# A change to a kernel

A Trainium2 kernel in raw Bass. Each change is traced through the code before it is run; then its result is given, and at the end why.

## The inputs

From the reference program:

~~~python
kernel_name = 'mk_hybrid_d1_jaxref_r8_a42d21'
~~~

The reference program's inputs, by name, type and shape:

~~~text
L0_attn_a_u: float32 [16, 256, 128]
L0_attn_a_W_in: float32 [548, 128]
L0_attn_a_conv_w: float32 [288, 1, 4]
L0_attn_a_conv_b: float32 [288]
L0_attn_a_dt_bias: float32 [4]
L0_attn_a_A_log: float32 [4]
L0_attn_a_D: float32 [4]
L0_attn_a_norm_w: float32 [256]
L0_attn_a_W_out: float32 [128, 256]
L0_attn_b_Win: float32 [512, 128]
L0_attn_b_A_log: float32 [256, 16]
L0_attn_b_WB: float32 [16, 128]
L0_attn_b_WC: float32 [16, 128]
L0_attn_b_Wdt: float32 [256, 128]
L0_attn_b_bdt: float32 [256]
L0_attn_b_dt_bias: float32 [256]
L0_attn_b_gamma: float32 [256]
L0_attn_b_beta: float32 [256]
L0_attn_b_Wout: float32 [128, 256]
L0_ffn_wqkv: float32 [2, 128, 1536]
L0_ffn_q_scale: float32 [2, 64]
L0_ffn_k_scale: float32 [2, 64]
L0_ffn_wo: float32 [2, 512, 128]
L0_ffn_ln_g: float32 [2, 128]
L0_ffn_ln_b: float32 [2, 128]
L0_ffn_w1: float32 [2, 128, 682]
L0_ffn_b1: float32 [2, 682]
L0_ffn_w2: float32 [2, 341, 128]
L0_ffn_b2: float32 [2, 128]
~~~

## The kernel

This version passes the check below. Parts that the changes do not touch are left out, as marked.

~~~python
import numpy as np
import concourse.bass as bass
from concourse import mybir
from contextlib import ExitStack
D, SEQ, BATCH = 128, 256, 16
NT = 2 * SEQ
PAIRS = BATCH // 2
NTOK = BATCH * SEQ
HEADS, DH, WINDOW, DEPTH = 8, 64, 64, 2
INNER = HEADS * DH
HID = 341
HID_TILES = [(0, 128), (128, 128), (256, HID - 256)]
DI = 256
NS = 16
SSD_HEADS = 4
CONV = 4
MASKED = -1e30
QK_SCALE = 8.0
SS_SCALE = 2.0 ** 32
SS_FLOOR = 2.0 ** -63
LN_UNSCALE = 16 * float(np.log(2.0))
NORM_CLIP = 1e12
EPS = 1e-5
def layout(sizes):
    at, out = 0, {}
    for name, n in sizes:
        out[name] = (at, n)
        at += n
    return out, at
FIRST, N_FIRST = layout([
# ... lines 31 to 33 left out
LAYER = [("wqkv", 3 * INNER), ("wo", 4 * 128), ("w1", 2 * HID), ("w2", 3 * 128),
         ("b1", 6), ("b2", 1), ("lg", 1), ("lb", 1), ("qks", 4 * DH)]
REST, N_REST = layout(
# ... lines 37 to 40 left out
BF, N_BF = layout([("ident16", 128), ("band", 384), ("causal", 384), ("sel", 32 * 128)])
def program(nc, x_in, first_in, rest_in, bf_in, out):
    f32, bf16 = mybir.dt.float32, mybir.dt.bfloat16
    ACT, ALU, AX = mybir.ActivationFunctionType, mybir.AluOpType, mybir.AxisListType
    ctx = ExitStack()
    with ctx:
        def sb(name, shape, dt=f32):
            return ctx.enter_context(nc.sbuf_tensor(name, shape, dt))
        def sem(name):
            return ctx.enter_context(nc.semaphore(name))
        X = sb("X", [128, NTOK])
# ... lines 52 to 54 left out
        def F(name, a=0, b=None, p=128):
            at, n = FIRST[name]
            return first[0:p, at + a:at + (n if b is None else b)]
        def W(name, a=0, b=None, p0=0, p=128):
            at, n = REST[name]
            return rest[p0:p, at + a:at + (n if b is None else b)]
        def T16(name, a=0, b=None, p=128):
            at, n = BF[name]
            return tabs16[0:p, at + a:at + (n if b is None else b)]
        ARENA = 24832
        arena = sb("arena", [128, ARENA])
        used = {}
        def shared(phase, shape):
            at = used.get(phase, 0)
            n = int(np.prod(shape[1:]))
            used[phase] = at + n
            assert used[phase] <= ARENA
            a = arena[0:shape[0], at:at + n]
            if len(shape) == 3:
                a = a.rearrange("p (a b) -> p a b", a=shape[1])
            if len(shape) == 4:
                a = a.rearrange("p (a b c) -> p a b c", a=shape[1], b=shape[2])
            return a
        psum = ctx.enter_context(nc.psum_tensor("psum", [128, 8, 512], f32))
        bank = [psum[:, k, :] for k in range(8)]
        STAT = bank[7]
        XC = sb("XC", [128, NT])
        CEN = sb("CEN", [128, NT])
        LSQ = sb("LSQ", [128, NT])
        LLOG = sb("LLOG", [128, NT])
        LRS = sb("LRS", [128, NT])
        ln_in = sem("ln_in")
        ln_mean = sem("ln_mean")
        ln_cen = sem("ln_cen")
# ... lines 89 to 92 left out
        ln_out = sem("ln_out")
        def ln_pe(pe, n, src):
            pe.wait_ge(ln_in, n + 1)
            nc.tensor.matmul(STAT, F("mean128"), src, start=True, stop=True).then_inc(ln_mean, 1)
            pe.wait_ge(ln_sq, n + 1)
            nc.tensor.matmul(STAT, F("mean128"), LSQ[:, :], start=True, stop=True).then_inc(ln_var, 1)
        def ln_act(act, n):
            act.wait_ge(ln_cen, n + 1)
            nc.scalar.activation(LSQ[:, :], CEN[:, :], ACT.Square).then_inc(ln_sq, 1)
            act.wait_ge(ln_var, n + 1)
            nc.scalar.activation(LLOG[:, :], STAT, ACT.Ln, bias=eps_col[:, :]).then_inc(ln_log, 1)
            act.wait_ge(ln_log, n + 1)
            nc.scalar.activation(LRS[:, :], LLOG[:, :], ACT.Exp, scale=-0.5).then_inc(ln_rs, 1)
        def ln_dve(dve, n, src, dst):
            dve.wait_ge(ln_mean, n + 1)
            nc.vector.tensor_tensor(CEN[:, :], src, STAT, ALU.subtract).then_inc(ln_cen, 1)
            dve.wait_ge(ln_rs, n + 1)
            dve.wait_ge(ln_cen, n + 1)
            nc.vector.tensor_tensor(dst, pair(CEN), pair(LRS), ALU.mult).then_inc(ln_out, 1)
        def pair(t):
            return t[:, :].rearrange("p (b t) -> p b t", b=2)
        eps_col = sb("eps_col", [128, 1])
# ... lines 115 to 132 left out
        XN = sb("XN", [128, 2, SEQ + CONV - 1])
        ZS = shared("ssd", [128, 2, NT])
        XA = shared("ssd", [128, 2, NT])
        BA = shared("ssd", [NS, NT])
        CA = shared("ssd", [NS, NT])
        sp = sb("sp", [128, 10, 16])
        adt = sb("adt", [128, 16])
        AM = sb("AM", [128, 2, 3, 128])
        LM = shared("ssd", [128, 2, 384])
        MM = shared("ssd", [128, 2, 384])
        XT = shared("ssd", [128, 4, DI])
        Y = shared("ssd", [128, 2, NT])
        YS = shared("ssd", [128, 2, NT])
# ... lines 146 to 169 left out
        SLOTS = DEPTH * PAIRS
        R = shared("layers", [128, 2, NT])
        QKT = [shared("layers", [128, 8, NT]) for _ in range(2)]
        VT = [shared("layers", [128, 4, INNER]) for _ in range(2)]
        OT = [shared("layers", [128, 4, NT]) for _ in range(2)]
        HA = sb("HA", [128, NT])
        HF = sb("HF", [128, NT])
        HN = sb("HN", [128, NT])
        SQ = shared("layers", [128, 2, INNER])
        CQ = shared("layers", [128, 2, INNER])
        SQN = shared("layers", [128, 2, INNER])
        QK = shared("layers", [128, 2, 2 * INNER])
        SS = sb("SS", [128, 2, 16])
        SL = sb("SL", [128, 2, 16])
        SR = sb("SR", [128, 2, 16])
        SC = sb("SC", [128, 2, 16])
        NB = sb("NB", [128, 2, 2])
        LS = sb("LS", [128, 2, 2])
        RC = sb("RC", [128, 2, 2])
        P = sb("P", [128, 2, 384])
        PT = shared("layers", [128, 2, 384])
        GE = shared("layers", [128, 3, NT])
        S_BANK, P_BANK, O_BANK, D_BANK = (0, 1), (2, 3), 4, (5, 6)
# ... lines 193 to 210 left out
        f_r2 = sem("f_r2")
# ... lines 212 to 225 left out
        f_qkt = sem("f_qkt")
        class Norm:
            def __init__(self, tag):
                (self.ready, self.mean, self.cen, self.sq, self.var, self.log, self.rs, self.out) = (
                    sem(f"{tag}_{x}") for x in ("ready", "mean", "cen", "sq", "var", "log", "rs", "out"))
        inner, outer = Norm("fi"), Norm("fo")
        used["mamba"] = used["ssd"]
        XI = shared("mamba", [128, 2, NT])
        SPB = shared("mamba", [128, 4, 2, NT])
        U = shared("mamba", [128, 2, NT])
        LD = shared("mamba", [128, 2, NT])
        BR = shared("mamba", [32, 2, NT])
        BS = sb("BS", [96, NT], bf16)
        RG = shared("mamba", [128, 2, NT])
        AB = shared("mamba", [128, 2, NT])
        WU = SPB[:, 0, :, :]
        VB = SPB[:, 1, :, :]
        HS = SPB[:, 2, :, :]
        PC = SPB[:, 3, :, :]
# ... lines 245 to 275 left out
        LN_A, LN_M = 0, PAIRS
        class Slot:
            def __init__(self, eng, ph, i, j):
                self.eng, self.ph, self.i, self.j = eng, ph, i, j
                self.stream, self.layer = j % 2, j % 4 // 2
            def wait(self, semaphore, per, n, slot=0):
                const = per * (SLOTS * self.ph + self.j + slot) + n
                if isinstance(self.i, int):
                    if 4 * per * self.i + const > 0:
                        self.eng.wait_ge(semaphore, 4 * per * self.i + const)
                else:
                    assert const > 0
                    self.eng.wait_ge(semaphore, self.i * (4 * per) + const)
            def pair(self, slot):
                m = self.j + slot
                return self.i * 2 + (2 * (m // 4) + m % 2)
            def wait_pair(self, semaphore, slot):
                m = self.j + slot
                const = PAIRS * self.ph + 2 * (m // 4) + m % 2 + 1
                self.eng.wait_ge(semaphore, self.i * 2 + const)
            def turns(self):
                return self.j % 4 in (3, 0)
        def passes(eng, ph, slot):
            slot(Slot(eng, ph, 0, -1), attention=False, post=False, pre=True)
            slot(Slot(eng, ph, 0, 0), attention=True, post=False, pre=True)
            with eng.Fori(0, SLOTS // 4 - 1) as i:
                for j in range(1, 5):
                    slot(Slot(eng, ph, i, j), attention=True, post=True, pre=True)
            for j in range(1, 4):
                slot(Slot(eng, ph, SLOTS // 4 - 1, j), attention=True, post=True, pre=j < 3)
            slot(Slot(eng, ph, SLOTS // 4, 0), attention=False, post=True, pre=False)
        @block.sync
        def _(sp_):
            sp_.dma_start(first[:, :], first_in).then_inc(in_first, 16)
            sp_.dma_start(X[:, :], x_in).then_inc(in_x, 16)
            sp_.dma_start(tabs16[:, :], bf_in).then_inc(in_first, 16)
            sp_.dma_start(rest[:, :], rest_in).then_inc(in_rest, 16)
            with sp_.Fori(0, PAIRS) as i:
                sp_.wait_ge(f_x, i + (PAIRS + 1))
                sp_.dma_start(out[:, bass.ds(i * NT, NT)], X[:, bass.ds(i * NT, NT)]).then_inc(out_done, 16)
            sp_.wait_ge(out_done, 16 * PAIRS)
# ... lines 317 to 343 left out
            def layers_pool(ph):
                passes(pool, ph, pool_slot)
# ... lines 346 to 358 left out
        def _(pe):
# ... lines 360 to 391 left out
                def segsum(q):
                    seg = bank[q % 2]
                    pe.wait_ge(a_am, i * 8 + (q + 1))
                    if q >= 2:
                        pe.wait_ge(a_lm, i * 8 + (q - 1))
                    mm(seg[:, 0:384], T16("ident16"), T16("causal"), start=True, stop=False)
                    mm(seg[:, 0:128], AM[:, q % 2, 0, :], F("le"), start=False, stop=False)
                    mm(seg[:, 128:256], AM[:, q % 2, 0, :], F("ones"), start=False, stop=False)
                    mm(seg[:, 128:256], AM[:, q % 2, 2, :], F("le"), start=False, stop=False)
                    mm(seg[:, 256:384], AM[:, q % 2, 1, :], F("le"), start=False, stop=True).then_inc(a_seg, 1)
                def head_out(q):
                    b, h = divmod(q, SSD_HEADS)
                    pe.wait_ge(a_mm, i * 8 + (q + 1))
                    y = bank[2 + h // 2][64 * (h % 2):64 * (h % 2) + 64, :]
                    xh = XT[:, :, DH * h:DH * h + DH]
                    mm(y[:, SEQ * b:SEQ * b + SEQ], xh[:, 2 * b, :], MM[:, q % 2, 0:256], start=True, stop=False)
                    mm(y[:, SEQ * b + 128:SEQ * b + SEQ], xh[:, 2 * b + 1, :], MM[:, q % 2, 256:384],
                       start=False, stop=True).then_inc(a_y, 1)
# ... lines 410 to 438 left out
            def scores(k, u):
                h, b = u % HEADS, u // HEADS
                k.wait(f_exp, 16, u - 1)
                k.wait(f_qkt, 4, 2 * b + 2)
                s, rows = bank[S_BANK[u % 2]], slice(64 * (h % 2), 64 * (h % 2) + 64)
                q, key = QKT[k.stream][rows, h // 2, :], QKT[k.stream][rows, 4 + h // 2, :]
                mm(s[:, 0:384], T16("ident16"), T16("band"), start=True, stop=False)
                mm(s[:, 0:192], q[:, SEQ * b + 128:SEQ * b + 256], key[:, SEQ * b + 64:SEQ * b + 256],
                   start=False, stop=False)
                mm(s[:, 256:384], q[:, SEQ * b:SEQ * b + 128], key[:, SEQ * b:SEQ * b + 128],
                   start=False, stop=True).then_inc(f_sim, 1)
            def flip(k, u):
                k.wait(f_p, 16, u + 1)
                k.wait(f_ptd if u % 2 else f_pta, 8, u // 2)
                for c in range(3):
                    last = nc.tensor.transpose(bank[P_BANK[u % 2]][:, 128 * c:128 * c + 128],
                                               P[:, u % 2, 128 * c:128 * c + 128], F("ident"))
                last.then_inc(f_ptp, 1)
            def weigh(k, u):
                h, b = u % HEADS, u // HEADS
                k.wait(f_ptd if u % 2 else f_pta, 8, u // 2 + 1)
                if u % 2 == 0:
                    k.wait(f_oe, 8, u // 2)
                if h == 0:
                    k.wait(f_v, 4, 2 * b + 2)
                o = bank[O_BANK][64 * (h % 2):64 * (h % 2) + 64, :]
                value = VT[k.stream][:, :, DH * h:DH * h + DH]
                mm(o[:, 128:256], value[:, 2 * b + 1, :], PT[:, u % 2, 128:256], start=True, stop=False)
                mm(o[:, 128:256], value[:, 2 * b, :], PT[:, u % 2, 0:128], start=False, stop=True)
                mm(o[:, 0:128], value[:, 2 * b, :], PT[:, u % 2, 256:384], start=True, stop=True).then_inc(f_pv, 1)
            def out_projection(k):
                l = (k.j - 1) % 4 // 2
                k.wait(f_oe, 8, 8, slot=-1)
                for j in range(4):
                    last = mm(STAT, W(f"wo{l}", 128 * j, 128 * j + 128), OT[(k.j - 1) % 2][:, j, :],
                              start=j == 0, stop=j == 3)
                last.then_inc(f_at, 1)
            def inner_mean(k):
                k.wait(inner.ready, 1, 1, slot=-1)
                mm(STAT, F("mean128"), HF[:, :], start=True, stop=True).then_inc(inner.mean, 1)
            def inner_var(k):
                k.wait(inner.sq, 1, 1, slot=-1)
                mm(STAT, F("mean128"), LSQ[:, :], start=True, stop=True).then_inc(inner.var, 1)
            GATE_BANK = (D_BANK[0], D_BANK[1], 7)
            def gate_half(k):
                l = (k.j - 1) % 4 // 2
                k.wait(inner.out, 1, 1, slot=-1)
                for m, (at, size) in enumerate(HID_TILES):
                    mm(bank[GATE_BANK[m]][0:size, :], W(f"w1{l}", HID + at, HID + at + size), HN[:, :],
                       start=True, stop=True).then_inc(f_g, 1)
            def other_half(k):
                l = (k.j - 1) % 4 // 2
                for m, (at, size) in enumerate(HID_TILES):
                    k.wait(f_ge, 3, m + 1, slot=-1)
                    mm(bank[GATE_BANK[m]][0:size, :], W(f"w1{l}", at, at + size), HN[:, :],
                       start=True, stop=True).then_inc(f_a, 1)
            def down_projection(k, m):
                l = (k.j - 1) % 4 // 2
                size = HID_TILES[m][1]
                k.wait(f_ga, 3, m + 1, slot=-1)
                last = mm(bank[D_BANK[0]], W(f"w2{l}", 128 * m, 128 * m + 128, p=size), GE[0:size, m, :],
                          start=m == 0, stop=m == 2)
                if m == 2:
                    last.then_inc(f_ff, 1)
            def outer_mean(k):
                k.wait_pair(outer.ready, 1)
                k.wait(f_r2, 1, 1, slot=-1)
                mm(bank[D_BANK[0]], F("mean128"), XC[:, :], start=True, stop=True).then_inc(outer.mean, 1)
            def outer_var(k):
                k.wait_pair(outer.sq, 1)
                mm(bank[D_BANK[0]], F("mean128"), LSQ[:, :], start=True, stop=True).then_inc(outer.var, 1)
            def project(k, tt):
                l = (k.j + 1) % 4 // 2
                if tt == 0:
                    k.wait(f_h, 1, 1, slot=1)
                elif tt == 1:
                    k.wait(f_prod, 4, 1, slot=1)
                else:
                    k.wait(f_qkt, 4, tt - 1, slot=1)
                x = HA[:, 128 * tt:128 * tt + 128]
                for part in range(2):
                    last = mm(bank[D_BANK[part]], x, W(f"wqkv{l}", INNER * part, INNER * part + INNER), start=True, stop=True)
                last.then_inc(f_pj, 1)
                k.wait(f_v, 4, tt, slot=1)
                mm(STAT, x, W(f"wqkv{l}", 2 * INNER, 3 * INNER), start=True, stop=True).then_inc(f_vp, 1)
            def to_features(k, tt):
                k.wait(f_qk, 4, tt + 1, slot=1)
                if tt < 3:
                    k.wait(f_prod, 4, tt + 2, slot=1)
                else:
                    k.wait(f_qkt, 4, 3, slot=1)
                for c in range(8):
                    last = nc.tensor.transpose(bank[D_BANK[c // 4]][:, 128 * (c % 4):128 * (c % 4) + 128],
                                               QK[:, tt % 2, 128 * c:128 * c + 128], F("ident"))
                last.then_inc(f_xp, 1)
            def pe_dense(k, h, post, pre):
                if post:
                    {0: lambda: out_projection(k), 2: lambda: inner_mean(k), 4: lambda: inner_var(k),
                     6: lambda: gate_half(k), 8: lambda: other_half(k), 10: lambda: down_projection(k, 0),
                     11: lambda: down_projection(k, 1), 12: lambda: down_projection(k, 2)}.get(h, lambda: None)()
                if pre and k.turns():
                    {14: lambda: outer_mean(k), 16: lambda: outer_var(k)}.get(h, lambda: None)()
                if pre:
                    {18: lambda: project(k, 0), 20: lambda: project(k, 1), 23: lambda: to_features(k, 0),
                     24: lambda: project(k, 2), 26: lambda: to_features(k, 1), 27: lambda: project(k, 3),
                     29: lambda: to_features(k, 2), 31: lambda: to_features(k, 3)}.get(h, lambda: None)()
            def pe_slot(k, attention, post, pre):
                if attention:
                    scores(k, 0)
                for u in range(16):
                    if attention and u < 15:
                        scores(k, u + 1)
                    pe_dense(k, 2 * u, post, pre)
                    if attention:
                        flip(k, u)
                    pe_dense(k, 2 * u + 1, post, pre)
                    if attention and u >= 1:
                        weigh(k, u - 1)
                if attention:
                    weigh(k, 15)
            def layers_pe(ph):
                passes(pe, ph, pe_slot)
            layers_pe(0)
            with pe.Fori(0, PAIRS) as i:
                ln_pe(pe, i + LN_M, XC[:, :])
                pe.wait_ge(ln_out, i + (LN_M + 1))
                for k in range(2):
                    mm(bank[k][:, :], W("b_wdt", 128 * k, 128 * k + 128), HN[:, :], start=True, stop=True).then_inc(m_pr, 1)
                for k in range(4):
                    mm(bank[2 + k][:, :], W("b_win", 128 * k, 128 * k + 128), HN[:, :], start=True, stop=True).then_inc(m_pr, 1)
                mm(bank[6][0:32, :], W("b_wbc"), HN[:, :], start=True, stop=True).then_inc(m_pr, 1)
                pe.wait_ge(m_bs, i * 3 + 3)
                pe.wait_ge(m_bd, i * 2 + 2)
                pe.wait_ge(m_ev, i * 4 + 4)
                pe.wait_ge(m_u, i + 1)
                def spread(s):
                    if s >= 3:
                        pe.wait_ge(m_pc, i * 32 + (2 * s - 4))
                    mm(spread_bank[s % 3][0][:, :], T16("sel", 128 * s, 128 * s + 128, p=96), BS[:, :], start=True, stop=True)
                    mm(spread_bank[s % 3][1][:, :], T16("sel", 128 * (NS + s), 128 * (NS + s) + 128, p=96), BS[:, :],
                       start=True, stop=True).then_inc(m_bc, 1)
# ... lines 580 to 601 left out
        def _(act):
            A = nc.scalar.activation
            EXP_LN = "natural_log_exp_and_others"
# ... lines 605 to 608 left out
            with act.Fori(0, PAIRS) as i:
# ... lines 610 to 627 left out
                for q in range(8):
                    act.wait_ge(a_seg, i * 8 + (q + 1))
                    if q >= 2:
                        act.wait_ge(a_mm, i * 8 + (q - 1))
                    A(LM[:, q % 2, :], bank[q % 2][:, 0:384], ACT.Exp).then_inc(a_lm, 1)
                for k in range(2):
                    act.wait_ge(a_yg, i * 2 + (k + 1))
                    A(YS[:, k, :], Y[:, k, :], ACT.Square).then_inc(a_ysq, 1)
                act.wait_ge(a_ms, i + 1)
                A(LLOG[:, :], STAT, ACT.Ln, bias=eps_col[:, :]).then_inc(a_log, 1)
                act.wait_ge(a_log, i + 1)
                A(LRS[:, :], LLOG[:, :], ACT.Exp, scale=-0.5).then_inc(a_rs, 1)
            act.wait_ge(pre_b, 1)
            def exponentials(k, u):
                k.wait(f_nb, 16, u + 1)
                k.wait(f_ptp, 16, u - 1)
                s = bank[S_BANK[u % 2]]
                A(P[:, u % 2, 64:256], s[:, 0:192], ACT.Exp, bias=NB[:, u % 2, 0:1], accum_out=LS[:, u % 2, 0:1])
                A(P[:, u % 2, 256:384], s[:, 256:384], ACT.Exp, bias=NB[:, u % 2, 1:2],
                  accum_out=LS[:, u % 2, 1:2]).then_inc(f_exp, 1)
            def flipped_act(k, u):
                k.wait(f_ptp, 16, u + 1)
                k.wait(f_pv, 16, u - 1)
                A(PT[:, 0, :], bank[P_BANK[0]][:, 0:384], ACT.Copy).then_inc(f_pta, 1)
            def output(k, n):
                b, j = divmod(n, 4)
                k.wait(f_pv, 16, 2 * n + 2)
                A(OT[k.stream][:, j, SEQ * b:SEQ * b + SEQ], bank[O_BANK][:, 0:256], ACT.Copy).then_inc(f_oe, 1)
            def square_centred(k, norm, wait):
                wait(norm.cen)
                A(LSQ[:, :], CEN[:, :], ACT.Square).then_inc(norm.sq, 1)
            def inverse_root(k, norm, wait, src):
                wait(norm.var)
                A(LLOG[:, :], src, ACT.Ln, bias=eps_col[:, :]).then_inc(norm.log, 1)
                wait(norm.log)
                A(LRS[:, :], LLOG[:, :], ACT.Exp, scale=-0.5).then_inc(norm.rs, 1)
            def gelus(k):
                l = (k.j - 1) % 4 // 2
                for m, (at, size) in enumerate(HID_TILES):
                    k.wait(f_g, 3, m + 1, slot=-1)
                    A(GE[0:size, m, :], bank[(D_BANK[0], D_BANK[1], 7)[m]][0:size, :], ACT.Gelu,
                      bias=b1f[0:size, l, 3 + m:4 + m]).then_inc(f_ge, 1)
                nc.scalar.preload_act_table_set(EXP_LN)
            def squares(k, tt):
                k.wait(f_pj, 4, tt + 1, slot=1)
                k.wait(f_ss, 4, tt, slot=1)
                A(SQ[:, :, :], qk_bank, ACT.Square).then_inc(f_sq, 1)
            def values(k, tt):
                k.wait(f_vp, 4, tt + 1, slot=1)
                A(VT[(k.j + 1) % 2][:, tt, :], STAT, ACT.Copy).then_inc(f_v, 1)
            def norms(k, tt):
                k.wait(f_ss, 4, tt + 1, slot=1)
                A(SL[:, tt % 2, :], SS[:, tt % 2, :], ACT.Ln, bias=floor_col[:, :], scale=SS_SCALE).then_inc(f_sl, 1)
                k.wait(f_sl, 4, tt + 1, slot=1)
                A(SR[:, tt % 2, :], SL[:, tt % 2, :], ACT.Exp, bias=unscale_col[:, :], scale=-0.5).then_inc(f_sr, 1)
            def features(k, tt):
                k.wait(f_xp, 4, tt + 1, slot=1)
                A(QKT[(k.j + 1) % 2][:, :, 128 * tt:128 * tt + 128], qk_bank.rearrange("p a (c t) -> p (a c) t", t=128),
                  ACT.Copy).then_inc(f_qkt, 1)
            def act_dense(k, h, post, pre):
                if post:
                    inner_at = lambda s: k.wait(s, 1, 1, slot=-1)
                    {3: lambda: square_centred(k, inner, inner_at), 5: lambda: inverse_root(k, inner, inner_at, STAT),
                     7: lambda: gelus(k)}.get(h, lambda: None)()
                if pre and k.turns():
                    outer_at = lambda s: k.wait_pair(s, 1)
                    {15: lambda: square_centred(k, outer, outer_at),
                     17: lambda: inverse_root(k, outer, outer_at, bank[D_BANK[0]])}.get(h, lambda: None)()
                if pre:
                    {19: lambda: (squares(k, 0), values(k, 0)), 20: lambda: norms(k, 0),
                     21: lambda: (squares(k, 1), values(k, 1)), 22: lambda: norms(k, 1), 24: lambda: features(k, 0),
                     25: lambda: (squares(k, 2), values(k, 2)), 26: lambda: norms(k, 2), 27: lambda: features(k, 1),
                     28: lambda: (squares(k, 3), values(k, 3)), 29: lambda: norms(k, 3), 30: lambda: features(k, 2),
                     31: lambda: features(k, 3)}.get(h, lambda: None)()
            def act_slot(k, attention, post, pre):
                if attention:
                    exponentials(k, 0)
                for u in range(16):
                    if attention and u < 15:
                        exponentials(k, u + 1)
                    act_dense(k, 2 * u, post, pre)
                    if attention and u % 2 == 0:
                        flipped_act(k, u)
                        if u >= 2:
                            output(k, u // 2 - 1)
                    act_dense(k, 2 * u + 1, post, pre)
                if attention:
                    output(k, 7)
            def layers_act(ph):
                nc.scalar.preload_act_table_set(EXP_LN)
                passes(act, ph, act_slot)
            layers_act(0)
            with act.Fori(0, PAIRS) as i:
                nc.scalar.preload_act_table_set(EXP_LN)
                ln_act(act, i + LN_M)
                for k in range(2):
                    act.wait_ge(m_pr, i * 7 + (k + 1))
                    A(SPB[:, 0, k, :], bank[k][:, :], ACT.Abs, bias=dt_bias_b[:, k:k + 1]).then_inc(m_a1, 1)
                act.wait_ge(m_a1, i * 2 + 2)
                A(SPB[:, 1, :, :], SPB[:, 0, :, :], ACT.Exp, scale=-1.0).then_inc(m_a2, 1)
                act.wait_ge(m_d, i * 8 + 1)
                A(SPB[:, 3, :, :], SPB[:, 2, :, :], ACT.Ln).then_inc(m_a3, 1)
                for k in range(2):
                    act.wait_ge(m_pr, i * 7 + (k + 3))
# ... lines 732 to 738 left out
                act.wait_ge(m_d, i * 8 + 8)
                A(LD[:, :, :], SPB[:, 3, :, :], ACT.Ln).then_inc(m_ld, 1)
                for k in range(2):
                    act.wait_ge(m_pr, i * 7 + (k + 5))
# ... lines 743 to 764 left out
        def _(dve):
            v = nc.vector
            TT, TS, STT = v.tensor_tensor, v.tensor_scalar, v.scalar_tensor_tensor
# ... lines 768 to 852 left out
            TS(sg_bias[:, :], W("b_alog"), -1.0, float(np.log(2.0)), ALU.mult, ALU.add)
            TS(th_bias[:, :], W("b_alog"), -0.5, float(0.5 * np.log(2.0)), ALU.mult, ALU.add).then_inc(pre_b, 1)
            dve.wait_ge(pre_b, 1)
            dve.wait_ge(a_x, PAIRS)
            def shifted(src, dst, done):
                v.tensor_copy(dst[0:64, :], src[0:64, :])
                v.tensor_copy(dst[64:128, :].rearrange("p (b t) -> p b t", b=2)[:, :, 1:],
                              src[64:128, :].rearrange("p (b t) -> p b t", b=2)[:, :, 0:SEQ - 1]).then_inc(done, 1)
            def maxima(k, u):
                k.wait(f_sim, 16, u + 1)
                k.wait(f_exp, 16, u - 1)
                v.reduce_max(NB[:, u % 2, :], bank[S_BANK[u % 2]][:, 0:384].rearrange("p (k s) -> p k s", k=2), AX.X,
                             negate=True).then_inc(f_nb, 1)
            def probabilities(k, u):
                k.wait(f_exp, 16, u + 1)
                v.reciprocal(RC[:, u % 2, :], LS[:, u % 2, :]).then_inc(f_rc, 1)
                k.wait(f_rc, 16, u + 1)
                TS(P[:, u % 2, 64:256], P[:, u % 2, 64:256], RC[:, u % 2, 0:1], None, ALU.mult)
                TS(P[:, u % 2, 256:384], P[:, u % 2, 256:384], RC[:, u % 2, 1:2], None, ALU.mult).then_inc(f_p, 1)
            def flipped_dve(k, u):
                k.wait(f_ptp, 16, u + 1)
                k.wait(f_pv, 16, u - 1)
                v.tensor_copy(PT[:, 1, :], bank[P_BANK[1]][:, 0:384]).then_inc(f_ptd, 1)
            def after_attention(k):
                s = (k.j - 1) % 2
                k.wait(f_at, 1, 1, slot=-1)
                TT(R[:, s, :], R[:, s, :], STAT, ALU.add).then_inc(f_r1, 1)
                k.wait(f_r1, 1, 1, slot=-1)
                shifted(R[:, s, :], HF, inner.ready)
            def centre(src, mean, norm, wait):
                wait(norm.mean)
                TT(CEN[:, :], src, mean, ALU.subtract).then_inc(norm.cen, 1)
            def normalise(dst, norm, wait):
                wait(norm.rs)
                wait(norm.cen)
                TT(dst, CEN[:, :], LRS[:, :], ALU.mult).then_inc(norm.out, 1)
            def gated(k):
                l = (k.j - 1) % 4 // 2
                for m, (at, size) in enumerate(HID_TILES):
                    k.wait(f_a, 3, m + 1, slot=-1)
                    STT(GE[0:size, m, :], bank[(D_BANK[0], D_BANK[1], 7)[m]][0:size, :], b1f[0:size, l, m:m + 1],
                        GE[0:size, m, :], ALU.add, ALU.mult).then_inc(f_ga, 1)
            def after_feed_forward(k, pre):
                s, l = (k.j - 1) % 2, (k.j - 1) % 4 // 2
                k.wait(f_ff, 1, 1, slot=-1)
                STT(R[:, s, :], bank[D_BANK[0]], W(f"b2{l}"), R[:, s, :], ALU.add, ALU.add).then_inc(f_r2, 1)
                k.wait(f_r2, 1, 1, slot=-1)
                if l == DEPTH - 1:
                    xs = X[:, bass.ds(k.pair(-1) * NT, NT)]
                    TT(xs, xs, R[:, s, :], ALU.add).then_inc(f_x, 1)
                elif pre:
                    shifted(R[:, s, :], HA, f_h)
            def next_pair(k, post):
                v.tensor_copy(XC[:, :], X[:, bass.ds(k.pair(1) * NT, NT)]).then_inc(outer.ready, 1)
            def begin_pair(k, post):
                s = (k.j + 1) % 2
                if post:
                    k.wait_pair(f_x, -1)
                normalise(R[:, s, :], outer, lambda x: k.wait_pair(x, 1))
                k.wait_pair(outer.out, 1)
                shifted(R[:, s, :], HA, f_h)
            def products(k, tt):
                l = (k.j + 1) % 4 // 2
                k.wait(f_sq, 4, tt + 1, slot=1)
                k.wait(f_rope, 4, tt, slot=1)
                x = qk_bank.rearrange("p a (h r d) -> p a h r d", h=HEADS, r=2)
                cos = tab[:, l, tt % 2, 0:2, :].unsqueeze(2).to_broadcast([128, 2, HEADS, DH])
                TT(CQ[:, :, :].rearrange("p a (h d) -> p a h d", h=HEADS), qk_bank.rearrange("p a (h d) -> p a h d", h=HEADS),
                   cos, ALU.mult)
                y = SQN[:, :, :].rearrange("p a (h r d) -> p a h r d", h=HEADS, r=2)
                for r in range(2):
                    sin = tab[:, l, tt % 2, 2:4, 32 * r:32 * r + 32].unsqueeze(2).to_broadcast([128, 2, HEADS, 32])
                    last = TT(y[:, :, :, r, :], x[:, :, :, 1 - r, :], sin, ALU.mult)
                last.then_inc(f_prod, 1)
            def sums(k, tt):
                k.wait(f_sq, 4, tt + 1, slot=1)
                v.reduce_sum(SS[:, tt % 2, :], SQ[:, :, :].rearrange("p a (h d) -> p (a h) d", d=DH), AX.X).then_inc(f_ss, 1)
            def clipped(k, tt):
                k.wait(f_sr, 4, tt + 1, slot=1)
                k.wait(f_qk, 4, tt - 1, slot=1)
                TS(SC[:, tt % 2, :], SR[:, tt % 2, :], NORM_CLIP, None, ALU.min).then_inc(f_sc, 1)
            def dve_dense(k, h, post, pre):
                if post:
                    inner_at = lambda s: k.wait(s, 1, 1, slot=-1)
                    {1: lambda: after_attention(k), 3: lambda: centre(HF[:, :], STAT, inner, inner_at),
                     5: lambda: normalise(HN[:, :], inner, inner_at), 9: lambda: gated(k),
                     13: lambda: after_feed_forward(k, pre)}.get(h, lambda: None)()
                if pre and k.turns():
                    outer_at = lambda s: k.wait_pair(s, 1)
                    {12: lambda: next_pair(k, post), 15: lambda: centre(XC[:, :], bank[D_BANK[0]], outer, outer_at),
                     17: lambda: begin_pair(k, post)}.get(h, lambda: None)()
                if pre:
                    {19: lambda: (sums(k, 0), products(k, 0)), 20: lambda: clipped(k, 0),
                     21: lambda: (sums(k, 1), products(k, 1)), 22: lambda: clipped(k, 1),
                     25: lambda: (sums(k, 2), products(k, 2)), 26: lambda: clipped(k, 2),
                     28: lambda: (sums(k, 3), products(k, 3)), 29: lambda: clipped(k, 3)}.get(h, lambda: None)()
            def dve_slot(k, attention, post, pre):
                if attention:
                    maxima(k, 0)
                    probabilities(k, 0)
                for u in range(16):
                    if attention and u < 15:
                        maxima(k, u + 1)
                    dve_dense(k, 2 * u, post, pre)
                    if attention and u < 15:
                        probabilities(k, u + 1)
                    dve_dense(k, 2 * u + 1, post, pre)
                    if attention and u % 2:
                        flipped_dve(k, u)
            def layers_dve(ph):
                passes(dve, ph, dve_slot)
            layers_dve(0)
            dve.wait_ge(f_x, PAIRS)
            with dve.Fori(0, PAIRS) as i:
                xs = X[:, bass.ds(i * NT, NT)]
                v.tensor_copy(XC[:, :], xs).then_inc(ln_in, 1)
                dve.wait_ge(ln_in, i + (LN_M + 1))
                ln_dve(dve, i + LN_M, XC[:, :], pair(HN))
# ... lines 971 to 1000 left out
                def times_b(k):
                    if k % 2 == 0:
                        dve.wait_ge(m_bc, i * 16 + (k // 2 + 1))
                    dve.wait_ge(m_wu, i * 32 + (k + 1))
                    if k >= 2:
                        dve.wait_ge(m_hs, i * 64 + (2 * k - 2))
                    TT(VB[:, k % 2, :], WU[:, k % 2, :], spread_bank[k // 2 % 3][0][:, :], ALU.mult).then_inc(m_vb, 1)
                def states(k):
                    dve.wait_ge(m_vb, i * 32 + (k + 1))
                    dve.wait_ge(m_ab, i * 32 + (k + 1))
                    if k >= 2:
                        dve.wait_ge(m_pc, i * 32 + (k - 1))
                    for b in range(2):
                        cols = slice(SEQ * b, SEQ * b + SEQ)
                        v.tensor_tensor_scan(HS[:, k % 2, cols], AB[:, k % 2, cols], VB[:, k % 2, cols], 0.0,
                                             ALU.mult, ALU.add).then_inc(m_hs, 1)
                def times_c(k):
                    dve.wait_ge(m_hs, i * 64 + (2 * k + 2))
                    if k >= 2:
                        dve.wait_ge(m_acc, i * 32 + (k - 1))
                    TT(PC[:, k % 2, :], HS[:, k % 2, :], spread_bank[k // 2 % 3][1][:, :], ALU.mult).then_inc(m_pc, 1)
# ... lines 1022 to 1058 left out
    scale = base[None, :] ** ((t.astype(np.float64) - SEQ // 2) / (WINDOW // 2))[:, None]
    cos, sin = np.cos(freqs), np.sin(freqs)
    def halves(a, sign):
        return np.concatenate([sign * a, a], 1)
# ... lines 1063 to 1081 left out
def pack(sizes, total, parts, dtype):
    out = np.zeros((128, total), dtype)
    for name, (at, n) in sizes.items():
        a = parts[name]
        out[:a.shape[0], at:at + n] = a
    return out
def kernel(**inputs):
# ... lines 1089 to 1094 left out
    A = {k[10:]: a for k, a in g.items() if k.startswith("L0_attn_a_")}
    B = {k[10:]: a for k, a in g.items() if k.startswith("L0_attn_b_")}
    L = {k[7:]: a for k, a in g.items() if k.startswith("L0_ffn_")}
    def cols(a, n):
        return a.reshape(n, 128, -1).transpose(1, 0, 2).reshape(128, -1)
    f.update({
        "a_win": A["W_in"].T, "a_convw": np.tile(A["conv_w"][:, 0, :].T.reshape(1, -1), (128, 1)),
        "a_convb": cols(A["conv_b"][:256, None], 2), "a_convb_bc": A["conv_b"][256:].reshape(2, NS).T,
        "a_dtb": np.tile(A["dt_bias"][None, :], (128, 4)), "a_alog": np.tile(A["A_log"][None, :], (128, 4)),
        "a_d": cols(np.repeat(A["D"], DH)[:, None], 2), "a_normw": cols(A["norm_w"][:, None], 2),
        "a_wout": cols(A["W_out"].T, 2)})
    for l in range(DEPTH):
# ... lines 1107 to 1111 left out
        r.update({
# ... lines 1113 to 1115 left out
            f"qks{l}": np.tile(np.concatenate([qs, ks, np.roll(qs, DH // 2), np.roll(ks, DH // 2)])[None, :], (128, 1))})
# ... lines 1117 to 1123 left out
    args = [nc.dram_tensor(f"in_{k}", a.shape, mybir.dt.from_np(a.dtype), kind="ExternalInput").ap()
            for k, a in arrays.items()]
    out = nc.dram_tensor("out", (D, NTOK), mybir.dt.float32, kind="ExternalOutput").ap()
# ... lines 1127 to 1130 left out
~~~

## The check

Each version is built for the chip and then run in the instruction-level simulator with its race detector on. The run must end, and the outputs must be finite and agree with the reference within bounds. A version can fail by a data race, a semaphore race, a deadlock, NaN or inf, wrong values, a read of memory that it has not written, or a refusal by the build. The simulator fills memory that was never written with NaN and refuses most reads of bytes that still belong to an earlier tile.

## Change 1, to the kernel above

~~~diff
--- before.py
+++ after.py
@@ -81,8 +81,9 @@
         XC = sb("XC", [128, NT])
         CEN = sb("CEN", [128, NT])
         LSQ = sb("LSQ", [128, NT])
-        LLOG = sb("LLOG", [128, NT])
-        LRS = sb("LRS", [128, NT])
+        LLOG = LRS = LSQ
+        CEN2 = sb("CEN2", [128, NT])
+        LSQ2 = sb("LSQ2", [128, NT])
         ln_in = sem("ln_in")
         ln_mean = sem("ln_mean")
         ln_cen = sem("ln_cen")
@@ -483,6 +484,7 @@
             def gate_half(k):
                 l = (k.j - 1) % 4 // 2
                 k.wait(inner.out, 1, 1, slot=-1)
+                k.wait(f_qkt, 4, 4)
                 for m, (at, size) in enumerate(HID_TILES):
                     mm(bank[GATE_BANK[m]][0:size, :], W(f"w1{l}", HID + at, HID + at + size), HN[:, :],
                        start=True, stop=True).then_inc(f_g, 1)
@@ -502,11 +504,11 @@
                     last.then_inc(f_ff, 1)
             def outer_mean(k):
                 k.wait_pair(outer.ready, 1)
-                k.wait(f_r2, 1, 1, slot=-1)
+                k.wait(f_qkt, 4, 4)
                 mm(bank[D_BANK[0]], F("mean128"), XC[:, :], start=True, stop=True).then_inc(outer.mean, 1)
             def outer_var(k):
                 k.wait_pair(outer.sq, 1)
-                mm(bank[D_BANK[0]], F("mean128"), LSQ[:, :], start=True, stop=True).then_inc(outer.var, 1)
+                mm(bank[D_BANK[0]], F("mean128"), LSQ2[:, :], start=True, stop=True).then_inc(outer.var, 1)
             def project(k, tt):
                 l = (k.j + 1) % 4 // 2
                 if tt == 0:
@@ -532,22 +534,33 @@
                                                QK[:, tt % 2, 128 * c:128 * c + 128], F("ident"))
                 last.then_inc(f_xp, 1)
             def pe_dense(k, h, post, pre):
-                if post:
-                    {0: lambda: out_projection(k), 2: lambda: inner_mean(k), 4: lambda: inner_var(k),
-                     6: lambda: gate_half(k), 8: lambda: other_half(k), 10: lambda: down_projection(k, 0),
-                     11: lambda: down_projection(k, 1), 12: lambda: down_projection(k, 2)}.get(h, lambda: None)()
-                if pre and k.turns():
-                    {14: lambda: outer_mean(k), 16: lambda: outer_var(k)}.get(h, lambda: None)()
-                if pre:
-                    {18: lambda: project(k, 0), 20: lambda: project(k, 1), 23: lambda: to_features(k, 0),
-                     24: lambda: project(k, 2), 26: lambda: to_features(k, 1), 27: lambda: project(k, 3),
-                     29: lambda: to_features(k, 2), 31: lambda: to_features(k, 3)}.get(h, lambda: None)()
+                if h == 0 and post:
+                    out_projection(k)
+                elif h == 1 and pre and k.turns():
+                    outer_mean(k)
+                elif h == 3 and post:
+                    inner_mean(k)
+                elif h == 5 and pre and k.turns():
+                    outer_var(k)
+                elif h == 6 and post:
+                    inner_var(k)
+                elif h == 9 and post:
+                    gate_half(k)
+                elif h == 12 and post:
+                    other_half(k)
+                elif h in (14, 15, 16) and post:
+                    down_projection(k, h - 14)
+                elif h in (19, 21, 25, 28) and pre:
+                    project(k, (19, 21, 25, 28).index(h))
+                elif h in (23, 26, 29, 31) and pre:
+                    to_features(k, (23, 26, 29, 31).index(h))
             def pe_slot(k, attention, post, pre):
                 if attention:
                     scores(k, 0)
+                    scores(k, 1)
                 for u in range(16):
-                    if attention and u < 15:
-                        scores(k, u + 1)
+                    if attention and u < 14:
+                        scores(k, u + 2)
                     pe_dense(k, 2 * u, post, pre)
                     if attention:
                         flip(k, u)
@@ -653,14 +666,14 @@
                 b, j = divmod(n, 4)
                 k.wait(f_pv, 16, 2 * n + 2)
                 A(OT[k.stream][:, j, SEQ * b:SEQ * b + SEQ], bank[O_BANK][:, 0:256], ACT.Copy).then_inc(f_oe, 1)
-            def square_centred(k, norm, wait):
+            def square_centred(norm, wait, centred, square):
                 wait(norm.cen)
-                A(LSQ[:, :], CEN[:, :], ACT.Square).then_inc(norm.sq, 1)
-            def inverse_root(k, norm, wait, src):
+                A(square, centred, ACT.Square).then_inc(norm.sq, 1)
+            def inverse_root(norm, wait, variance, root):
                 wait(norm.var)
-                A(LLOG[:, :], src, ACT.Ln, bias=eps_col[:, :]).then_inc(norm.log, 1)
+                A(root, variance, ACT.Ln, bias=eps_col[:, :]).then_inc(norm.log, 1)
                 wait(norm.log)
-                A(LRS[:, :], LLOG[:, :], ACT.Exp, scale=-0.5).then_inc(norm.rs, 1)
+                A(root, root, ACT.Exp, scale=-0.5).then_inc(norm.rs, 1)
             def gelus(k):
                 l = (k.j - 1) % 4 // 2
                 for m, (at, size) in enumerate(HID_TILES):
@@ -685,20 +698,27 @@
                 A(QKT[(k.j + 1) % 2][:, :, 128 * tt:128 * tt + 128], qk_bank.rearrange("p a (c t) -> p (a c) t", t=128),
                   ACT.Copy).then_inc(f_qkt, 1)
             def act_dense(k, h, post, pre):
-                if post:
-                    inner_at = lambda s: k.wait(s, 1, 1, slot=-1)
-                    {3: lambda: square_centred(k, inner, inner_at), 5: lambda: inverse_root(k, inner, inner_at, STAT),
-                     7: lambda: gelus(k)}.get(h, lambda: None)()
-                if pre and k.turns():
-                    outer_at = lambda s: k.wait_pair(s, 1)
-                    {15: lambda: square_centred(k, outer, outer_at),
-                     17: lambda: inverse_root(k, outer, outer_at, bank[D_BANK[0]])}.get(h, lambda: None)()
-                if pre:
-                    {19: lambda: (squares(k, 0), values(k, 0)), 20: lambda: norms(k, 0),
-                     21: lambda: (squares(k, 1), values(k, 1)), 22: lambda: norms(k, 1), 24: lambda: features(k, 0),
-                     25: lambda: (squares(k, 2), values(k, 2)), 26: lambda: norms(k, 2), 27: lambda: features(k, 1),
-                     28: lambda: (squares(k, 3), values(k, 3)), 29: lambda: norms(k, 3), 30: lambda: features(k, 2),
-                     31: lambda: features(k, 3)}.get(h, lambda: None)()
+                def inner_at(semaphore):
+                    k.wait(semaphore, 1, 1, slot=-1)
+                def outer_at(semaphore):
+                    k.wait_pair(semaphore, 1)
+                if h == 3 and pre and k.turns():
+                    square_centred(outer, outer_at, CEN2[:, :], LSQ2[:, :])
+                elif h == 5 and post:
+                    square_centred(inner, inner_at, CEN[:, :], LSQ[:, :])
+                elif h == 7 and post:
+                    inverse_root(inner, inner_at, STAT, LSQ[:, :])
+                elif h == 10 and post:
+                    gelus(k)
+                if h == 8 and pre and k.turns():
+                    inverse_root(outer, outer_at, bank[D_BANK[0]], LSQ2[:, :])
+                if h in (20, 22, 26, 29) and pre:
+                    squares(k, (20, 22, 26, 29).index(h))
+                    values(k, (20, 22, 26, 29).index(h))
+                if h in (21, 23, 27, 30) and pre:
+                    norms(k, (21, 23, 27, 30).index(h))
+                if h in (24, 27, 30, 31) and pre:
+                    features(k, (24, 27, 30, 31).index(h))
             def act_slot(k, attention, post, pre):
                 if attention:
                     exponentials(k, 0)
@@ -879,13 +899,13 @@
                 TT(R[:, s, :], R[:, s, :], STAT, ALU.add).then_inc(f_r1, 1)
                 k.wait(f_r1, 1, 1, slot=-1)
                 shifted(R[:, s, :], HF, inner.ready)
-            def centre(src, mean, norm, wait):
+            def centre(norm, wait, src, mean, dst):
                 wait(norm.mean)
-                TT(CEN[:, :], src, mean, ALU.subtract).then_inc(norm.cen, 1)
-            def normalise(dst, norm, wait):
+                TT(dst, src, mean, ALU.subtract).then_inc(norm.cen, 1)
+            def normalise(norm, wait, centred, root, dst):
                 wait(norm.rs)
                 wait(norm.cen)
-                TT(dst, CEN[:, :], LRS[:, :], ALU.mult).then_inc(norm.out, 1)
+                TT(dst, centred, root, ALU.mult).then_inc(norm.out, 1)
             def gated(k):
                 l = (k.j - 1) % 4 // 2
                 for m, (at, size) in enumerate(HID_TILES):
@@ -902,13 +922,13 @@
                     TT(xs, xs, R[:, s, :], ALU.add).then_inc(f_x, 1)
                 elif pre:
                     shifted(R[:, s, :], HA, f_h)
-            def next_pair(k, post):
+            def next_pair(k):
                 v.tensor_copy(XC[:, :], X[:, bass.ds(k.pair(1) * NT, NT)]).then_inc(outer.ready, 1)
             def begin_pair(k, post):
                 s = (k.j + 1) % 2
                 if post:
                     k.wait_pair(f_x, -1)
-                normalise(R[:, s, :], outer, lambda x: k.wait_pair(x, 1))
+                normalise(outer, lambda x: k.wait_pair(x, 1), CEN2[:, :], LSQ2[:, :], R[:, s, :])
                 k.wait_pair(outer.out, 1)
                 shifted(R[:, s, :], HA, f_h)
             def products(k, tt):
@@ -932,27 +952,39 @@
                 k.wait(f_qk, 4, tt - 1, slot=1)
                 TS(SC[:, tt % 2, :], SR[:, tt % 2, :], NORM_CLIP, None, ALU.min).then_inc(f_sc, 1)
             def dve_dense(k, h, post, pre):
-                if post:
-                    inner_at = lambda s: k.wait(s, 1, 1, slot=-1)
-                    {1: lambda: after_attention(k), 3: lambda: centre(HF[:, :], STAT, inner, inner_at),
-                     5: lambda: normalise(HN[:, :], inner, inner_at), 9: lambda: gated(k),
-                     13: lambda: after_feed_forward(k, pre)}.get(h, lambda: None)()
-                if pre and k.turns():
-                    outer_at = lambda s: k.wait_pair(s, 1)
-                    {12: lambda: next_pair(k, post), 15: lambda: centre(XC[:, :], bank[D_BANK[0]], outer, outer_at),
-                     17: lambda: begin_pair(k, post)}.get(h, lambda: None)()
-                if pre:
-                    {19: lambda: (sums(k, 0), products(k, 0)), 20: lambda: clipped(k, 0),
-                     21: lambda: (sums(k, 1), products(k, 1)), 22: lambda: clipped(k, 1),
-                     25: lambda: (sums(k, 2), products(k, 2)), 26: lambda: clipped(k, 2),
-                     28: lambda: (sums(k, 3), products(k, 3)), 29: lambda: clipped(k, 3)}.get(h, lambda: None)()
+                def inner_at(semaphore):
+                    k.wait(semaphore, 1, 1, slot=-1)
+                def outer_at(semaphore):
+                    k.wait_pair(semaphore, 1)
+                if h == 0 and pre and k.turns():
+                    next_pair(k)
+                elif h == 1 and post:
+                    after_attention(k)
+                elif h == 4 and post:
+                    centre(inner, inner_at, HF[:, :], STAT, CEN[:, :])
+                elif h == 8 and post:
+                    normalise(inner, inner_at, CEN[:, :], LSQ[:, :], HN[:, :])
+                elif h == 13 and post:
+                    gated(k)
+                elif h == 17 and post:
+                    after_feed_forward(k, pre)
+                if h == 2 and pre and k.turns():
+                    centre(outer, outer_at, XC[:, :], bank[D_BANK[0]], CEN2[:, :])
+                if h == 18 and pre and k.turns():
+                    begin_pair(k, post)
+                if h in (20, 22, 26, 29) and pre:
+                    sums(k, (20, 22, 26, 29).index(h))
+                    products(k, (20, 22, 26, 29).index(h))
+                if h in (21, 23, 27, 30) and pre:
+                    clipped(k, (21, 23, 27, 30).index(h))
             def dve_slot(k, attention, post, pre):
                 if attention:
                     maxima(k, 0)
+                    maxima(k, 1)
                     probabilities(k, 0)
                 for u in range(16):
-                    if attention and u < 15:
-                        maxima(k, u + 1)
+                    if attention and u < 14:
+                        maxima(k, u + 2)
                     dve_dense(k, 2 * u, post, pre)
                     if attention and u < 15:
                         probabilities(k, u + 1)
~~~

### Trace

1. The diff, in order.
   - `LLOG = LRS = LSQ`; new SBUF tensors `CEN2` and `LSQ2`. Five tensors become five (LLOG and LRS go), so SBUF does not grow.
   - `gate_half` gains `k.wait(f_qkt, 4, 4)`.
   - `outer_mean` swaps its wait on `f_r2` for `k.wait(f_qkt, 4, 4)`; `outer_var` reads `LSQ2`.
   - `pe_dense` gets new places: outer mean and variance at h 1 and 5, inner at 3 and 6, gate 9, other half 12, down 14 to 16, project 19/21/25/28.
   - `pe_slot` issues scores two ahead, on banks 0 and 1.
   - ACT helpers take explicit operands, with new places: outer square 3, inner square 5, inner root 7, outer root 8, gelus 10.
   - DVE helpers likewise: `next_pair` 0, outer centre 2, inner centre 4, inner normalise 8, gated 13, feed forward 17, `begin_pair` 18. `dve_slot` runs maxima two ahead.

2. Does the alias break the first LayerNorm? `ln_act` writes the log after `ln_var`, so PE has finished reading the square. The in-place Exp waits on `ln_log`. The next Square waits on `ln_cen` n+2. That increment comes from a VectorE instruction behind the multiply that read the root. The Trainium skill's PSUM page describes VectorE's queue as strict FIFO, so the old root has been consumed. In-place activation reads and writes the same fp32 elements one by one. The alias holds in the printed lines.

3. Scores two ahead: can `scores(k, u+2)` overwrite a live bank? It waits for `f_exp` at 16·slot + u+1, so the exponentials of u are complete. Those waited for `f_nb` of u, so the maxima have read the bank too. At the slot start, `scores(k, 1)` waits for 16·slot, which is every exponential of the previous slot. Last trip: u=13 issues scores 15. Each unit is issued once.

4. Maxima two ahead: `maxima(k, u+2)` overwrites `NB[:, u%2]` after `f_exp` u+1, so exp(u) has read it. `LS[:, u%2]` is rewritten by exp(u+2), which waits for `f_ptp` u+1. That is flip(u), which comes after `f_p` and hence after the reciprocal of u. No cycle appears: at u=5, DVE needs scores 7, PE needs exp 5, and ACT issued exp 5 in its trip 4 needing only nb 5 and flip 3.

5. Outer chain buffers. `next_pair` writes XC at h 0. Centre at h 2 writes CEN2, ACT at h 3 writes LSQ2 after `outer.cen`, and PE at h 5 reads LSQ2 after `outer.sq`. ACT at h 8 overwrites LSQ2 after `outer.var`, and DVE at h 18 reads both after `outer.rs`. The inner chain keeps CEN and LSQ, so the SBUF sides are separate. Every SBUF operand has a writer before its first read.

6. PSUM for the outer chain: the mean and the variance both go to `bank[D_BANK[0]]`, bank 5. The mean at slot j waits for `f_qkt` 4·j+4, the end of the previous slot's `features(3)`, the last reader of banks 5 and 6. For j=-1 the value is 0 and the wait is skipped. The previous slot's feed-forward read of bank 5 came before its projections through `f_h`. The variance matmul follows `outer.sq`, hence the centre's read of the mean. Closed by `k.wait_pair(outer.sq, 1)`.

7. Who next writes bank 5 in the same slot? In a slot with post, pre and turn all true, `gate_half` at h 9 does, with m=0 and `GATE_BANK[0] = D_BANK[0]`. The last outer reader is ACT's `inverse_root(outer, outer_at, bank[D_BANK[0]], LSQ2[:, :])` at h 8. Is the gate ordered after that Ln? The slots are those with `self.j % 4 in (3, 0)`. Slot 0 has post False, so slot 3 (i=0, j=3) is the first.

8. The waits of `gate_half` in slot 3 are:
   - `inner.out`, count 3. Its increment comes from DVE h 8, which waits for `inner.rs`, incremented by ACT at h 7. The outer Ln is issued at h 8, behind that increment.
   - `f_qkt` 16, which belongs to slot 2's features.

   Inherited PE waits: `scores(k, 6)` needs exp 4, issued in ACT trip 3. `flip(k, 4)` needs `f_p` 5 and `f_pta` 8·slot+2, which is flipped_act(2) in ACT trip 2. `weigh(k, 3)` comes after the gate. None reaches ACT's h 8, in trip 4. `f_p` 5 comes from DVE's probabilities of 4, which need exp 4 only.

9. Could DVE supply the order? It waits for `outer.rs` only in `begin_pair` at h 18. PE never waits for `outer.log` or `outer.rs` before h 9. The Ln read of bank 5 and the gate's matmul write, on the same bank and all four quadrants, are therefore unordered. The skill's PSUM page says that TensorE writing while ScalarE reads one bank and quadrant is a collision, and the hardware does not arbitrate. In the old order the outer chain ran at 14 to 17, after `f_r2`, so the gate could not meet it. This is a data race in slot 3, repeated in slots 4, 7, 8, 11 and 12.

10. Remaining uses of banks. The gate into bank 7 follows the inner Ln of STAT through `inner.out`. `out_projection` writes STAT after `f_oe` 8 of the previous slot, issued on ACT behind `values(3)`. `project(0)` waits for `f_h`, after the feed-forward's read of bank 5. These close.

11. Can the new `f_qkt` wait be met everywhere? `features` adds 4 per slot with pre true. Those slots are -1, 0, 1 to 12 and then 13 and 14, which is 16 slots and 64 increments. Slot 15's gate waits for 4·15+4 = 64, which is met. The closing slot is `Slot(eng, ph, SLOTS // 4, 0)`, with i=4, j=0 and post True. Its gate waits for 4·4·4 + 4 = 68. No printed line raises `f_qkt` beyond 64 while PE is still in `layers_pe(0)`. PE stops there for ever: `f_g` is never raised, so gelus, gated and `f_x` 8 never come.

12. The left-out `pool_slot` cannot read PSUM, and the use of `f_qkt` by `scores` at 4 per slot agrees with four increments from ACT alone.

13. Two faults stand: the unordered bank 5 pair in slot 3, and the unmeetable 68 in the final slot. The first is met far earlier in the run, and a race detector that follows ordering should report it there. If it judged only by actual overlap and the Ln happened to finish first, the run would hang at the end. The forecast is a data race, with deadlock as the alternative.

Verdict before the run: it fails with a data race (chance of passing: 2 in 100).

### Result

The version deadlocked.

~~~text
DeadlockException: Deadlock detected!
simulate(): machine quiescent with 35 timeline(s) still parked — deadlock:
  core 0 I-10838: parked on SemWait { wait: SyncWait { sync_type: semaphore, id: 162, ant_name: Some("f_sq"), wait_mode: sem_ge_imm, wait_value: Some(8), wait_reg: None }, receive_overhead_ns: 7 }
  core 0 I-1274: parked on SemWait { wait: SyncWait { sync_type: semaphore, id: 168, ant_name: Some("f_prod"), wait_mode: sem_ge_imm, wait_value: Some(8), wait_reg: None }, receive_overhead_ns: 29 }
  core 0 I-15231: parked on SemWait { wait: SyncWait { sync_type: semaphore, id: 158, ant_name: Some("f_x"), wait_mode: sem_ge_reg, wait_value: None, wait_reg: Some("SP_tmp_61") }, receive_overhead_ns: 0 }
[cut]
~~~

## Trying a fix

The printed part of the message, which is cut, parks one instruction on `f_sq` 8 and one on `f_prod` 8. In slot 0 these are VectorE's `products(3)` or `sums(3)` (4·1+3+1) and PE's `to_features(2)` (4·1+2+2). ACT's `squares(3)` sits at h 29, behind `output(6)` in trip 14, which needs `f_pv` 14 from `weigh(13)`. PE issues `weigh(13)` after `to_features(2)` at h 29, which needs `products(3)`, hence `squares(3)`: a cycle. The change's ACT place 29, formerly 28, set it off. `squares(3)` must precede `output(6)`; place 28 needs only `project(3)`, already issued. Moving PE's transpose would also do, but this touches one engine. Two hidden faults are mended too: step 11's unmeetable 68 and step 9's unordered bank 5.

~~~diff
--- before.py
+++ after.py
@@ -485,5 +485,6 @@
                 l = (k.j - 1) % 4 // 2
                 k.wait(inner.out, 1, 1, slot=-1)
-                k.wait(f_qkt, 4, 4)
+                if k.j:
+                    k.wait(f_qkt, 4, 4)
                 for m, (at, size) in enumerate(HID_TILES):
                     mm(bank[GATE_BANK[m]][0:size, :], W(f"w1{l}", HID + at, HID + at + size), HN[:, :],
@@ -711,9 +712,9 @@
                 elif h == 10 and post:
                     gelus(k)
-                if h == 8 and pre and k.turns():
+                if h == 6 and pre and k.turns():
                     inverse_root(outer, outer_at, bank[D_BANK[0]], LSQ2[:, :])
-                if h in (20, 22, 26, 29) and pre:
-                    squares(k, (20, 22, 26, 29).index(h))
-                    values(k, (20, 22, 26, 29).index(h))
+                if h in (20, 22, 26, 28) and pre:
+                    squares(k, (20, 22, 26, 28).index(h))
+                    values(k, (20, 22, 26, 28).index(h))
                 if h in (21, 23, 27, 30) and pre:
                     norms(k, (21, 23, 27, 30).index(h))
~~~

At ACT h 28 `squares(3)` needs `project(3)`, which PE issues before `flip(14)`, so the cycle opens. With the outer root at h 6, ACT waits for `outer.log` before raising `inner.rs`, so the gate's `inner.out` covers the bank 5 read. Only the closing slot has `post` with j equal to 0, so the gate never waits for 68. The main remaining risk is the left-out Pool order and left-out users of the aliased `LSQ`; a pass is likely. Chance of passing: 83 in 100.

The patched version passed the check.

The run confirms that the three edits together pass, though not on a chip; none was tested alone. The patch cures the cycle, giving up the later place of `squares(3)` and `values(3)`. By the printed waits, moving `to_features(2)` to h 30, behind `weigh(13)`, would open it too, and that also touches one engine. The try's "place 28 needs only `project(3)`" is false: `squares` also waits for `f_ss`. The printed message names no engine: `sums(3)`, issued ahead of `products(3)`, and `to_features(2)` are read from the printed waits, and left-out Pool lines may wait at the same counts. The cycle itself stands on printed lines alone.

## Why change 1 failed

The deciding rule comes from the code: each engine's waits stand in its own stream, so a wait also holds back every increment issued behind it. Before the change ACT issued `squares(k, 3)` ahead of `flipped_act(k, 14)` and `output(k, 6)`, and that place protected PE's `to_features(k, 2)`. Slot -1 has no attention, so it passes. A chip would hang too, since no increment can arrive.

The trace in hindsight. No step walked h 19 to 31, where `project`, `squares`, `values`, `norms`, `sums`, `products` and `clipped` had each moved one place later, while `to_features` and `features` kept theirs. Step 4 tested for a cycle at u=5 only and wrote "No cycle appears"; in trip 14 one does. Step 10 closed `project(0)` and went no further. Step 11 counted the total of `f_qkt`, not the order in which engines reach their waits. Placing trip 14 of PE, ACT and DVE side by side would have shown `output(k, 6)` between the two dense places.

Step 13's "Two faults stand" is therefore incomplete, and its forecast that the race detector reports the bank 5 pair in slot 3 is false: slot 0 hangs before slot 3. Its alternative, a hang at the end on the wait for 68, is not the deadlock that came. Its two faults do hold by the code, though neither was reached in the failing run. In step 2, VectorE's strict FIFO queue is the PSUM page's statement.

To carry over. When a change moves stages within hand-interleaved engine streams, lay the streams of all engines side by side, trip by trip, and follow each wait to its producer's place, above all where a dense stage sits between an attention wait and the instruction that feeds it. Do this for the first slot with attention before ranking later races.
